# A change to a kernel

A Trainium2 kernel in raw Bass. Each change is traced through the code before it is run; then its result is given, and at the end why.

## The inputs

From the reference program:

~~~python
kernel_name = 'mk_recurrent_d1_jaxref_r8_d03f1b'
_drawn_inputs = setup_inputs
def setup_inputs(seed: int=0):
    np.random.seed(seed)
    _w = jnp.asarray
    def _L0_attn_setup():
        import jax, jax.numpy as jnp
        import numpy as np
        B, SQ, H = (2, 256, 256)
        NH = 16
        HN = H // NH
        key = jax.random.key(seed)
        ks = jax.random.split(key, 6)
        query = jax.random.normal(ks[0], (B, SQ, H), dtype=jnp.float32)
        k_in = jax.random.normal(ks[1], (B, SQ, H), dtype=jnp.float32)
        v_in = jax.random.normal(ks[2], (B, SQ, H), dtype=jnp.float32)
        Wqkv = jax.random.normal(ks[3], (3 * H, H), dtype=jnp.float32) * (1.0 / np.sqrt(H))
        Wproj = jax.random.normal(ks[4], (H, H), dtype=jnp.float32) * (1.0 / np.sqrt(H))
        bproj = jnp.zeros((H,), dtype=jnp.float32)
        return {'query': query, 'key': k_in, 'value': v_in, 'Wqkv': Wqkv, 'Wproj': Wproj, 'bproj': bproj}
    _L0_attn_in = _L0_attn_setup()
    def _L0_ffn_setup():
        import jax, jax.numpy as jnp
        import numpy as np
        L, N, E, H, K = (256, 8, 256, 1024, 8)
        key = jax.random.key(seed)
        ks = jax.random.split(key, 6)
        return {'x': jax.random.normal(ks[0], (L, N, E), dtype=jnp.float32), 'proj1': jax.random.normal(ks[1], (H, E), dtype=jnp.float32) * 0.02, 'proj1_bias': jax.random.normal(ks[2], (H,), dtype=jnp.float32) * 0.02, 'proj2': jax.random.normal(ks[3], (E, H), dtype=jnp.float32) * 0.02, 'proj2_bias': jax.random.normal(ks[4], (E,), dtype=jnp.float32) * 0.02, 'gate_w': jax.random.normal(ks[5], (E, K), dtype=jnp.float32)}
    _L0_ffn_in = _L0_ffn_setup()
    _d = {'L0_attn_query': _L0_attn_in['query'], 'L0_attn_key': _L0_attn_in['key'], 'L0_attn_value': _L0_attn_in['value'], 'L0_attn_Wqkv': _L0_attn_in['Wqkv'], 'L0_attn_Wproj': _L0_attn_in['Wproj'], 'L0_attn_bproj': _L0_attn_in['bproj'], 'L0_ffn_proj1': _L0_ffn_in['proj1'], 'L0_ffn_proj1_bias': _L0_ffn_in['proj1_bias'], 'L0_ffn_proj2': _L0_ffn_in['proj2'], 'L0_ffn_proj2_bias': _L0_ffn_in['proj2_bias'], 'L0_ffn_gate_w': _L0_ffn_in['gate_w']}
    _x0 = _d['L0_attn_query']
    _d['L0_attn_query'] = jax.random.normal(jax.random.fold_in(jax.random.key(seed), 1), (4, 256, 256), dtype=_x0.dtype)
    del _x0
    return _d
def setup_inputs(seed=0):
    import zlib
    import numpy as np
    out = dict(_drawn_inputs(seed))
    spreads = {'L0_attn_bproj': (0.0, 2.0)}
    factors = {'L0_attn_Wqkv': 6.253,
     'L0_attn_Wproj': 6.218,
     'L0_ffn_proj1': 5.661,
     'L0_ffn_proj1_bias': 8.0,
     'L0_ffn_proj2': 4.859,
     'L0_ffn_proj2_bias': 8.0}
    for name, (base, spread) in spreads.items():
        noise = np.random.default_rng([zlib.crc32(name.encode()), seed]).standard_normal(out[name].shape)
        drawn = base * np.exp(spread * noise) if base else spread * noise
        out[name] = jnp.asarray(drawn.astype(out[name].dtype))
    for name, factor in factors.items():
        out[name] = (out[name] * factor).astype(out[name].dtype)
    return out
~~~

## The kernel

This version passes the check below. Parts that the changes do not touch are left out, as marked.

~~~python
import concourse.bass as bass
from concourse import mybir
from contextlib import ExitStack
B, SQ, E = 4, 256, 256
NH, HN = 16, 16
F = 1024
P = 128
TOK = B * SQ
TT = TOK // P
HALF = TOK // 2
KC = E // P
FC = F // P
EPS = 1e-5
SCALE = HN ** -0.5
HP = NH // 2
GROUPS = B * 4
STK = 48
STM = STK + 2
WARM = 6
VW = HN + 1
CHUNKS = (0, 2, 1, 3)
PAIRS = ([(j, b) for half in range(2) for j in range(2) for b in (2 * half, 2 * half + 1)]
         + [(j, b) for j in range(2, 4) for b in range(B)])
def build_order():
    order = [("XT", 0)] + 2 * [("KEEP", 7)]
# ... lines 26 to 30 left out
    ffn = [("F2", u, part) for u in range(TT) for part in range(4)]
    filler = [(("F1", n), 1.9) for n in range(FC)] + [(("V", 1, p), 2) for p in range(2)]
    filler += [(s, 1) for s in ffn[:4 * TT // 2]] + [(("F1", n), 1.9) for n in range(FC, 2 * FC)]
    ffn = ffn[4 * TT // 2:]
    first = 3 * 1.9
    share = (sum(w for _, w in filler) - first) / (len(PAIRS) - 1)
    at = 0
    for n in range(len(PAIRS)):
        while filler and at < first + n * share - 0.5:
            step, w = filler.pop(0)
            order.append(step)
            at += w
        order += [("S", 2 * n), ("S", 2 * n + 1)]
        if n >= 2 and PAIRS[n - 2][1] == B - 1 and PAIRS[n - 2][0] < 3:
            order.append(("MT", PAIRS[n - 2][0]))
    assert not filler
    order += [ffn.pop(0) for _ in range(2)]
    for d in range(GROUPS // 2 - 1):
        g = 2 * d
        order += [("ST", 2 * g), ("ST", 2 * g + 1)]
        if d >= 4:
            order += [("PJ", d - 4, 0), ("PJ", d - 4, 1), ("FIN", d - 4)]
        order += [ffn.pop(0) for _ in range(2)]
        if 2 <= d < 6:
            order.append(("TURN", d % 2, d // 2 - 1))
        if d == 1:
            order.append(("MT", 3))
        order += [("ST", 2 * g + 2), ("ST", 2 * g + 3)]
        if d >= 1:
            order.append(("PV", g - 1))
        order.append(("PV", g))
    assert not ffn
    order.append(("GATE",))
    order += [("ST", 28), ("ST", 29), ("PJ", 3, 0), ("PJ", 3, 1), ("FIN", 3), ("PV", 13),
              ("ST", 30), ("ST", 31), ("PJ", 4, 0), ("PJ", 4, 1), ("PV", 14), ("FIN", 4), ("PV", 15)]
    return order + [("PJ", 5, 0), ("PJ", 5, 1), ("PJ", 6, 0), ("PJ", 7, 0), ("FIN", 5), ("PJ", 6, 1), ("FIN", 6),
                    ("PJ", 7, 1), ("FIN", 7)]
def layer_kernel(nc, x, wqkv, w1, b1, w2, b2, wp, bp, out):
    f32, f32r = mybir.dt.float32, mybir.dt.float32r
    ALU, ACT, AX = mybir.AluOpType, mybir.ActivationFunctionType, mybir.AxisListType
    order = build_order()
    def steps(*kinds):
        return [s for s in order if s[0] in kinds]
    ctx = ExitStack()
    with ctx:
        def sem(name):
            return ctx.enter_context(nc.semaphore(name))
        slab = 53184
        arena = ctx.enter_context(nc.sbuf_tensor("arena", [P, slab], f32))
        base = nc.sbuf_base - slab * 4
        used = [0]
        def at(name, shape, dtype, where=None):
            size = 4
            for n in shape[1:]:
                size *= n
            if where is None:
                where = used[0]
                used[0] += (size + 31) // 32 * 32
                assert used[0] <= slab * 4, (name, used[0])
            return nc.alloc_sbuf_tensor_at(name, shape, dtype, offset=base + where)
        KB = 1024
# ... lines 92 to 99 left out
        PT = at("PT", [P, 4, 2, 2, SQ], f32, stage_at)
# ... lines 101 to 106 left out
        qs = at("qs", [P, HP, TOK], f32r)
# ... lines 108 to 112 left out
        xb = at("xb", [P, TT, E], f32, xTh_at)
        fin = at("fin", [P, 4, E], f32, xTl_at)
# ... lines 115 to 135 left out
        VA = at("VA", [P, TT, NH, VW], f32)
        ident = at("ident", [P, P], f32)
        ones = at("ones", [2, SQ], f32)
        warm = at("warm", [P, HALF // 2], f32, stage_at + 28 * KB)
        cd = at("cd", [P, 2, SQ], f32)
        b1s = at("b1s", [P, FC], f32)
        b2s = at("b2s", [P, E], f32)
        bps = at("bps", [P, E], f32)
        stats = at("stats", [P, TT, 6], f32)
        mv = at("mv", [P, TT, 2], f32)
        veps = at("veps", [P, TT], f32)
        mhalf = at("mhalf", [P, TT], f32)
        rstd = at("rstd", [P, TT], f32)
        negm = at("negm", [P, HP // 2, 2, 2, 2, B], f32)
        mm = at("mm", [2 * HP * 2, 2, 2, P], f32r)
        rc = at("rc", [P, 2, SQ // 32], f32)
        bank = ctx.enter_context(nc.psum_tensor("bank", [P, 8, HALF], f32))
        x_in = [sem(f"x_in{b}") for b in range(B)]
        wqkv_in = [sem(f"wqkv_in{c}") for c in range(3)]
        w1_in, w2_in, wp_in, bias_in = (sem(n) for n in ("w1_in", "w2_in", "wp_in", "bias_in"))
        x_again = sem("x_again")
        stored = [sem(f"stored{u}") for u in range(TT)]
        ident_set, ident_ready, ones_ready, va_ones, mhalf_set = (
            sem(n) for n in ("ident_set", "ident_ready", "ones_ready", "va_ones", "mhalf_set"))
        wqk_hi, wqk_lo, wv_hi, wv_lo, w1_hi, w1_lo, w2_hi, w2_lo = (
            sem(n) for n in ("wqk_hi", "wqk_lo", "wv_hi", "wv_lo", "w1_hi", "w1_lo", "w2_hi", "w2_lo"))
        stats_done, mv_done, veps_done, rstd_done, xn_done = (
            sem(n) for n in ("stats_done", "mv_done", "veps_done", "rstd_done", "xn_done"))
        xt_made, xt_hi, xt_lo = sem("xt_made"), sem("xt_hi"), sem("xt_lo")
        qk_made, qk_hi, qk_lo = sem("qk_made"), sem("qk_hi"), sem("qk_lo")
        v_made, v_out, f1_made, gelu_done = sem("v_made"), sem("v_out"), sem("f1_made"), sem("gelu_done")
        h_hi, h_lo, warm_set = sem("h_hi"), sem("h_lo"), sem("warm_set")
        stacked = [[sem(f"stacked{h}{q}") for q in range(2)] for h in range(2)]
        ones_rows = sem("ones_rows")
        s_made, max_done, st_made, exp_done = sem("s_made"), sem("max_done"), sem("st_made"), sem("exp_done")
        mt_made, m_hi, m_lo = sem("mt_made"), sem("m_hi"), sem("m_lo")
        m_rows = [sem(f"m_rows{j}") for j in range(HP // 2)]
        pv_made, cd_out, rc_done, norm_done = (sem(n) for n in ("pv_made", "cd_out", "rc_done", "norm_done"))
        turned, ct_hi, ct_lo, wp_hi, wp_lo = (sem(n) for n in ("turned", "ct_hi", "ct_lo", "wp_hi", "wp_lo"))
        f2_made, b2_half, yh_done, th_done, gate_done, bg_done, xb_done = (
            sem(n) for n in ("f2_made", "b2_half", "yh_done", "th_done", "gate_done", "bg_done", "xb_done"))
        pj_made, gated, fin_done = sem("pj_made"), sem("gated"), sem("fin_done")
        first_s, late = order.index(("S", 0)), order.index(("F2", TT // 2, 0))
        ring = ("QK", "V", "F1", "MT")
        def banks():
            home, free, taken, turn, count = {}, {}, {}, 0, {}
            for n, s in enumerate(order):
                kind = s[0]
                if kind in ("GATE", "TURN", "FIN", "KEEP") or (kind == "F2" and s[2] > 0) or (kind == "PJ" and s[2] > 0):
                    continue
                if kind == "QA":
                    home[s] = (4 + s[1],)
                    continue
                count[kind] = count.get(kind, 0) + 1
                if kind == "XT":
                    home[s] = (2 * (s[1] % 2), 2 * (s[1] % 2) + 1)
                elif kind == "S":
                    home[s] = (2 * (s[1] % 3), 2 * (s[1] % 3) + 1)
                elif kind == "ST":
                    home[s] = (4, 5) if s[1] % 2 == 0 else (0, 1)
                elif kind == "PV":
                    home[s] = (2 + s[1] % 2,)
                elif s[:2] == ("PJ", TT - 2):
                    home[s] = (4,)
                elif kind == "F2" and s[1] >= TT // 2:
                    home[s] = (7 - s[1] % 2,)
                elif kind == "PJ":
                    home[s] = (6,) if s[1] in (0, 4, 7) else (7,)
                elif (kind in ring and not (kind == "MT" and n > late)) or (kind == "F2" and s[1] < TT // 2):
                    home[s] = (4 + turn % 4,) if n < first_s and kind != "F2" else (6 + turn % 2,)
                    turn += 1
                else:
                    home[s] = (7,)
                free[s] = list(dict.fromkeys(taken[k] for k in home[s] if k in taken))
                done = {"XT": xt_lo, "QK": qk_lo, "V": v_out, "F1": gelu_done, "F2": yh_done, "MT": m_lo, "S": max_done,
                        "ST": exp_done, "PV": cd_out, "PJ": gated}[kind]
                for k in home[s]:
                    taken[k] = (done, count[kind] * (KC if kind == "XT" else 1))
            return home, free
        home, free = banks()
        def bank_of(*s):
            return bank[:, home[s][0], :]
        def exp_of(w):
            return PT[:, w % 6] if w % 6 < 4 else PT_more[:, w % 6 - 4]
        def scores_of(*s):
            return bank[:, home[s][0]:home[s][0] + 2, :].rearrange("p a (q c) -> p a q c", q=2)
        def ctx_of(j):
            return ctxT_last if j == HP // 2 - 1 else ctxT
        def quarter(w, c, q):
            return w[:, c].rearrange("p k (q g r) -> p k q g r", q=2, r=4)[:, :, q]
        def as_loaded(c, q):
            return wqkv_raw[:, c].rearrange("p k (g q r) -> p k g q r", q=2, r=4)[:, :, :, q]
        block = ctx.enter_context(nc.Block())
        @block.sync
        def _(sp):
            x_t = x.rearrange("(b p t) e -> p b (t e)", p=P, t=2)
            out_t = out.rearrange("(b p t) e -> p b t e", p=P, t=2)
            for b in range(2):
                sp.dma_start(xs[:, 2 * b:2 * b + 2, :], x_t[:, b, :]).then_inc(x_in[b], 16)
            for c in range(2):
                sp.dma_start(wqkv_raw[:, c], wqkv[c]).then_inc(wqkv_in[c], 16)
            for b in range(2, B):
                sp.dma_start(xs[:, 2 * b:2 * b + 2, :], x_t[:, b, :]).then_inc(x_in[b], 16)
            sp.dma_start(wqkv_raw[:, 2], wqkv[2]).then_inc(wqkv_in[2], 16)
            sp.dma_start(w1_raw[:], w1).then_inc(w1_in, 16)
            sp.dma_start(w2_raw[:], w2).then_inc(w2_in, 16)
            sp.dma_start(b1s[:], b1).then_inc(bias_in, 16)
# ... lines 243 to 249 left out
            for par in range(2):
                sp.dma_start(ks[64 * par + STK:64 * par + STM, :, :].bitcast(f32)
                             .rearrange("p h (b t) -> p (h b) t", t=SQ),
                             ones[0:2, None, :].to_broadcast([2, HP * B, SQ])).then_inc(ones_rows, 16)
            for q in range(2):
                for h in range(2):
                    cols = slice(h * HALF, (h + 1) * HALF)
                    for i, stack, parts in ((q, qs, (0, 0, 1)), (2 + q, ks, (0, 1, 0))):
                        sp.wait_ge(qk_hi, 4 * h + CHUNKS.index(i) + 1)
                        sp.wait_ge(qk_lo, 4 * h + CHUNKS.index(i) + 1)
                        for n, part in enumerate(parts):
                            for par in range(2):
                                row = 64 * par + n
                                sp.dma_start(stack[row:row + STK:3, 4 * q:4 * q + 4, cols].bitcast(f32),
                                             stage[64 * par:64 * par + 64, h, i, part, :].bitcast(f32)
                                             ).then_inc(stacked[h][q], 16)
            for j in range(HP // 2):
                if j == 3:
                    sp.wait_ge(f1_made, 2 * FC)
                    sp.dma_start(xb[:].rearrange("p (b t) e -> p b (t e)", t=2), x_t).then_inc(x_again, 16)
                sp.wait_ge(m_hi, j + 1)
                sp.wait_ge(m_lo, j + 1)
                for qt in range(2):
                    for part in range(2):
                        rows = qs[STK + part:P:64, 2 * j:2 * j + 2, :].rearrange("a h (b q t) -> a (h b) q t", q=2, t=P)
                        sp.dma_start(rows[:, :, qt, :].bitcast(f32),
                                     mm[qt * NH:(qt + 1) * NH, j % 2, part, :].bitcast(f32)).then_inc(m_rows[j], 16)
            for u in range(TT):
                sp.wait_ge(fin_done, u + 1)
                sp.dma_start(out_t[:, u // 2, u % 2, :],
                             fin[:, u % 4, :]).then_inc(stored[u], 16)
            for u in range(TT):
                sp.wait_ge(stored[u], 16)
        @block.gpsimd
        def _(pool):
            nc.gpsimd.memset(mhalf[:], -0.5).then_inc(mhalf_set, 1)
            nc.gpsimd.memset(ident[:], 0.0).then_inc(ident_set, 1)
            pool.wait_ge(ident_set, 1)
            nc.gpsimd.affine_select(out=ident[:], in_=ident[:], compare_op=ALU.not_equal, fill=1.0, base=0,
                                    pattern=[[-1, P]], channel_multiplier=1).then_inc(ident_ready, 1)
            nc.gpsimd.memset(ones[:], 1.0).then_inc(ones_ready, 1)
            nc.gpsimd.memset(VA[:, :, :, HN:VW], 1.0).then_inc(va_ones, 1)
            def rsqrt(b):
                pool.wait_ge(veps_done, b + 1)
                nc.gpsimd.tensor_tensor(rstd[:, 2 * b:2 * b + 2], veps[:, 2 * b:2 * b + 2],
                                        mhalf[:, 2 * b:2 * b + 2], ALU.pow).then_inc(rstd_done, 1)
            pool.wait_ge(mhalf_set, 1)
            rsqrt(0)
            rsqrt(1)
            pool.wait_ge(wqk_lo, 2)
            pool.wait_ge(xn_done, 4)
            for q in range(2):
                pool.wait_ge(wqk_hi, q + 3)
                nc.gpsimd.tensor_tensor(quarter(wql, 1, q), as_loaded(1, q), quarter(wqh, 1, q).bitcast(f32),
                                        ALU.subtract).then_inc(wqk_lo, 1)
            rsqrt(2)
            pool.wait_ge(xn_done, 6)
            pool.wait_ge(wv_hi, 1)
            nc.gpsimd.tensor_tensor(wql[:, 2], wqkv_raw[:, 2], wqh[:, 2].bitcast(f32), ALU.subtract).then_inc(wv_lo, 1)
            rsqrt(3)
            pool.wait_ge(xn_done, 8)
            for kc in range(KC):
                pool.wait_ge(w1_hi, kc + 1)
                nc.gpsimd.tensor_tensor(w1l[:, kc, :], w1_raw[:, kc, :], w1h[:, kc, :].bitcast(f32),
                                        ALU.subtract).then_inc(w1_lo, 1)
            for q in range(2):
                pool.wait_ge(w2_hi, q + 1)
                fs = slice(4 * q, 4 * q + 4)
                nc.gpsimd.tensor_tensor(w2l[:, fs, :], w2_raw[:, fs, :], w2h[:, fs, :].bitcast(f32),
                                        ALU.subtract).then_inc(w2_lo, 1)
            for n in range(2 * FC):
                pool.wait_ge(h_hi, n + 1)
                nc.gpsimd.tensor_tensor(hTl[:, n % FC, :], hG[:, n % FC, :], hTh[:, n % FC, :].bitcast(f32),
                                        ALU.subtract).then_inc(h_lo, 1)
            pool.wait_ge(wp_hi, 1)
            nc.gpsimd.tensor_tensor(wpl[:], wps[:], wph[:].bitcast(f32), ALU.subtract).then_inc(wp_lo, 1)
            pool.wait_ge(x_again, 16)
            pool.wait_ge(bias_in, 48)
            def add_bias(u):
                pool.wait_ge(gate_done, u + 1)
                if u >= 2:
                    pool.wait_ge(xb_done, u - 1)
                nc.gpsimd.tensor_tensor(bg[:, u % 2, :], gate[:, u, :], bps[:], ALU.mult).then_inc(bg_done, 1)
                pool.wait_ge(bg_done, u + 1)
                nc.gpsimd.tensor_tensor(xb[:, u, :], xb[:, u, :], bg[:, u % 2, :], ALU.add).then_inc(xb_done, 1)
            n_gate = 0
            for s in order[order.index(("ST", 0)):]:
                if s[0] == "TURN":
                    kc, j = s[1:]
                    pool.wait_ge(turned, KC * j + kc + 1)
                    nc.gpsimd.tensor_copy(cTh[:, j % 2, kc, :], ctxT[:, kc, :]).then_inc(ct_hi, 1)
                last = 4 if s == ("ST", 0) else s[1] if s[0] == "F2" and s[2] == 3 else TT if s[0] == "GATE" else 0
                while n_gate < last:
                    add_bias(n_gate)
                    n_gate += 1
        @block.scalar
        def _(act):
            act.wait_ge(warm_set, 1)
            nc.scalar.activation(rc[0:1, 0, 0:1], warm[0:1, 0:1], ACT.Gelu)
            def high_wqk(c):
                act.wait_ge(wqkv_in[c], 16)
                for q in range(2):
                    nc.scalar.activation(quarter(wqh, c, q), as_loaded(c, q), ACT.Copy).then_inc(wqk_hi, 1)
            high_wqk(0)
            n_qk = n_v = n_f1 = n_mt = 0
            for s in order:
                if s[0] == "XT":
                    b = s[1]
                    act.wait_ge(xt_made, b + 1)
                    for kc in range(KC):
                        nc.scalar.activation(xTh[:, kc, b * SQ:(b + 1) * SQ], bank[:, home[("XT", b)][kc], 0:SQ],
                                             ACT.Copy).then_inc(xt_hi, 1)
                    if b == 0:
                        high_wqk(1)
                        act.wait_ge(wqkv_in[2], 16)
                        nc.scalar.activation(wqh[:, 2], wqkv_raw[:, 2], ACT.Copy).then_inc(wv_hi, 1)
                elif s[0] == "QK":
                    h, i = s[1:]
                    act.wait_ge(qk_made, n_qk + 1)
                    nc.scalar.activation(stage[:, h, i, 0, :], bank_of(*s), ACT.Copy,
                                         scale=SCALE if i < 2 else 1.0).then_inc(qk_hi, 1)
                    n_qk += 1
                    if n_qk in (2, 4):
                        act.wait_ge(w1_in, 16)
                        kc = n_qk // 2 - 1
                        nc.scalar.activation(w1h[:, kc, :], w1_raw[:, kc, :], ACT.Copy).then_inc(w1_hi, 1)
# ... lines 376 to 380 left out
                elif s[0] == "V":
# ... lines 382 to 384 left out
                    nc.scalar.activation(VA[:, tt:tt + 2, :, 0:HN],
                                         bank_of(*s).rearrange("p (t n d) -> p t n d", t=2, d=HN),
                                         ACT.Copy).then_inc(v_out, 1)
                    n_v += 1
                elif s[0] == "F1":
                    f = s[1] % FC
                    if n_f1 == 0:
                        act.wait_ge(bias_in, 48)
                        act.wait_ge(xt_made, B)
                    if n_f1 == FC:
                        act.wait_ge(f2_made, TT // 2)
                    if n_f1 == FC + 6:
                        act.wait_ge(wp_in, 128)
                        act.wait_ge(stacked[1][0], 192)
                        act.wait_ge(stacked[1][1], 192)
                        nc.scalar.activation(wph[:], wps[:], ACT.Copy).then_inc(wp_hi, 1)
                    act.wait_ge(f1_made, n_f1 + 1)
                    nc.scalar.activation(hG[:, f, :], bank_of(*s), ACT.Gelu,
                                         bias=b1s[:, f:f + 1]).then_inc(gelu_done, 1)
                    n_f1 += 1
                    act.wait_ge(gelu_done, n_f1)
                    nc.scalar.activation(hTh[:, f, :], hG[:, f, :], ACT.Copy).then_inc(h_hi, 1)
                elif s[0] == "MT":
                    if s[1] >= 2:
                        act.wait_ge(m_rows[s[1] - 2], 64)
                    act.wait_ge(mt_made, n_mt + 1)
                    nc.scalar.activation(mm[:, s[1] % 2, 0, :], bank_of(*s)[0:2 * HP * 2, 0:P], ACT.Copy).then_inc(m_hi, 1)
                    n_mt += 1
                elif s[0] == "ST":
                    w = s[1]
                    act.wait_ge(st_made, w + 1)
                    if w < 4:
                        act.wait_ge(stacked[0][0], 192)
                        act.wait_ge(stacked[0][1], 192)
                    if w in (4, 5):
                        act.wait_ge(f1_made, 2 * FC)
                    if w >= 6:
                        act.wait_ge(pv_made, (w - 6) // 2 + 1)
                    nc.scalar.activation(exp_of(w), scores_of(*s), ACT.Exp).then_inc(exp_done, 1)
                elif s[0] == "F2" and s[2] == 3:
                    u = s[1]
                    act.wait_ge(yh_done, u + 1)
                    if u >= 2:
                        act.wait_ge(gate_done, u - 1)
                    nc.scalar.activation(th[:, u % 2, :], yh[:, u % 2, :], ACT.Tanh).then_inc(th_done, 1)
        @block.vector
        def _(dve):
            def norm_stats(b):
                dve.wait_ge(x_in[b], 16)
                for t in (2 * b, 2 * b + 1):
                    nc.vector.bn_stats(stats[:, t, :], xs[:, t, :]).then_inc(stats_done, 1)
            def norm_eps(b):
                for t in (2 * b, 2 * b + 1):
                    dve.wait_ge(stats_done, t + 1)
                    nc.vector.bn_aggr(mv[:, t, :], stats[:, t, :]).then_inc(mv_done, 1)
                dve.wait_ge(mv_done, 2 * b + 2)
                nc.vector.tensor_scalar_add(veps[:, 2 * b:2 * b + 2], mv[:, 2 * b:2 * b + 2, 1],
                                            EPS).then_inc(veps_done, 1)
            def norm_apply(b):
                dve.wait_ge(rstd_done, b + 1)
                for t in (2 * b, 2 * b + 1):
                    nc.vector.tensor_scalar(xs[:, t, :], xs[:, t, :], mv[:, t, 0:1], rstd[:, t:t + 1],
                                            ALU.subtract, ALU.mult).then_inc(xn_done, 1)
            def finish_gate(u):
                dve.wait_ge(yh_done, u + 1)
                dve.wait_ge(th_done, u + 1)
                nc.vector.scalar_tensor_tensor(gate[:, u, :], th[:, u % 2, :], 1.0, yh[:, u % 2, :],
                                               ALU.add, ALU.mult).then_inc(gate_done, 1)
            nc.vector.memset(warm[:], 0.0).then_inc(warm_set, 1)
            norm_stats(0)
            norm_eps(0)
            norm_stats(1)
            norm_apply(0)
            norm_eps(1)
            for q in range(2):
                dve.wait_ge(wqk_hi, q + 1)
                nc.vector.tensor_tensor(quarter(wql, 0, q), as_loaded(0, q), quarter(wqh, 0, q).bitcast(f32),
                                        ALU.subtract).then_inc(wqk_lo, 1)
            n_qk = n_mt = 0
            for s in order:
                if s[0] == "XT":
                    b = s[1]
                    cols = slice(b * SQ, (b + 1) * SQ)
                    for kc in range(KC):
                        dve.wait_ge(xt_hi, KC * b + kc + 1)
                        nc.vector.tensor_tensor(xTl[:, kc, cols], bank[:, home[("XT", b)][kc], 0:SQ],
                                                xTh[:, kc, cols].bitcast(f32), ALU.subtract).then_inc(xt_lo, 1)
                    if b == 0:
                        norm_apply(1)
# ... lines 474 to 479 left out
                elif s[0] == "QK":
                    h, i = s[1:]
                    dve.wait_ge(qk_hi, n_qk + 1)
                    nc.vector.scalar_tensor_tensor(stage[:, h, i, 1, :], bank_of(*s),
                                                   SCALE if i < 2 else 1.0, stage[:, h, i, 0, :].bitcast(f32),
                                                   ALU.mult, ALU.subtract).then_inc(qk_lo, 1)
                    n_qk += 1
                    if n_qk == 1:
                        norm_apply(3)
                elif s == ("F1", 4):
                    dve.wait_ge(bias_in, 48)
                    nc.vector.tensor_scalar(b2s[:], b2s[:], 0.5, None, ALU.mult).then_inc(b2_half, 1)
                elif s[0] == "S":
                    j, b = PAIRS[s[1] // 2]
                    dve.wait_ge(s_made, s[1] + 1)
                    nc.vector.tensor_reduce(negm[:, j, :, :, s[1] % 2, b].rearrange("p q a -> p a q"), scores_of(*s),
                                            axis=AX.X, op=ALU.max, negate=True).then_inc(max_done, 1)
                elif s[0] == "MT":
                    dve.wait_ge(m_hi, n_mt + 1)
                    nc.vector.tensor_tensor(mm[:, s[1] % 2, 1, :], bank_of(*s)[0:2 * HP * 2, 0:P],
                                            mm[:, s[1] % 2, 0, :].bitcast(f32), ALU.subtract).then_inc(m_lo, 1)
                    n_mt += 1
                elif s[0] == "PV":
                    g = s[1]
                    j, b = divmod(g, B)
                    kc, odd = divmod(b, 2)
                    dve.wait_ge(pv_made, g + 1)
                    if g == 0:
                        dve.wait_ge(stacked[1][0], 192)
                        dve.wait_ge(stacked[1][1], 192)
                    if g >= 2:
                        dve.wait_ge(norm_done, g - 1)
                    nc.vector.transpose(cd[:, g % 2, :], bank_of(*s)[:, 0:SQ]).then_inc(cd_out, 1)
                    tv = cd[:, g % 2, :].rearrange("p (c r) -> p c r", r=32)
                    dve.wait_ge(cd_out, g + 1)
                    nc.vector.reciprocal(rc[:, g % 2], tv[:, :, HN]).then_inc(rc_done, 1)
                    dve.wait_ge(rc_done, g + 1)
                    if j >= 1:
# ... lines 518 to 527 left out
                elif s[0] == "F2" and s[2] == 3:
# ... lines 529 to 535 left out
                    nc.vector.scalar_tensor_tensor(yh[:, u % 2, :], bank_of("F2", u, 0)[:, 0:E], 0.5, b2s[:],
                                                   ALU.mult, ALU.add).then_inc(yh_done, 1)
                    if u >= 1:
                        finish_gate(u - 1)
                elif s[0] == "GATE":
                    finish_gate(TT - 1)
                elif s[0] == "TURN":
                    kc, j = s[1:]
                    dve.wait_ge(ct_hi, KC * j + kc + 1)
                    nc.vector.tensor_tensor(cTl[:, j % 2, kc, :], ctxT[:, kc, :],
                                            cTh[:, j % 2, kc, :].bitcast(f32), ALU.subtract).then_inc(ct_lo, 1)
                elif s[0] == "PJ" and s[2] == KC - 1:
                    u = s[1]
                    dve.wait_ge(pj_made, u + 1)
                    dve.wait_ge(gate_done, u + 1)
                    if u >= 4:
                        dve.wait_ge(stored[u - 4], 16)
                    nc.vector.tensor_tensor(fin[:, u % 4, :], bank_of("PJ", u, 0)[:, 0:E], gate[:, u, :],
                                            ALU.mult).then_inc(gated, 1)
                elif s[0] == "FIN":
                    u = s[1]
                    dve.wait_ge(gated, u + 1)
                    dve.wait_ge(xb_done, u + 1)
                    nc.vector.tensor_tensor(fin[:, u % 4, :], fin[:, u % 4, :], xb[:, u, :], ALU.add).then_inc(fin_done, 1)
        @block.tensor
        def _(pe):
            def product(dst, lhs, rhs, chunks, first=True, last=True, rhs_hi=None, lhs_lo=None, rhs_lo=None,
                        passes=((0, 0), (1, 0), (0, 1))):
                todo = [(kc, a, b) for a, b in passes for kc in chunks]
                for n, (kc, a, b) in enumerate(todo):
                    if rhs_hi and (a, b) == (0, 0):
                        pe.wait_ge(rhs_hi[0], rhs_hi[1] + kc + 1)
                    if rhs_lo and (a, b) == (0, 1):
                        pe.wait_ge(rhs_lo[0], rhs_lo[1] + kc + 1)
                    if lhs_lo and (a, b, kc) == (1, 0, chunks[0]):
                        pe.wait_ge(*lhs_lo)
                    m = nc.tensor.matmul(dst, lhs(kc, a), rhs(kc, b), start=first and n == 0,
                                         stop=last and n == len(todo) - 1)
                return m
            def wait_free(s):
                for done, value in free[s]:
                    pe.wait_ge(done, value)
            def warm_up():
                for _ in range(WARM):
                    nc.tensor.matmul(bank[:, 7, 0:HALF // 2], warm[:, 0:P], warm[:], start=True, stop=True)
            def project(s, at, width, **passes):
                i = s[2]
                cols = slice(at, at + width)
                seen = KC * (cols.stop // SQ - 1)
                return product(bank_of(*s)[:, at % HALF:at % HALF + width],
                               lambda kc, a: (wqh, wql)[a][:, i // 2, kc, (i % 2) * P:(i % 2 + 1) * P],
                               lambda kc, a: (xTh, xTl)[a][:, kc, cols], range(KC),
                               rhs_hi=(xt_hi, seen), lhs_lo=(wqk_lo, i + 1), rhs_lo=(xt_lo, seen), **passes)
# ... lines 589 to 591 left out
            for s in order:
# ... lines 593 to 598 left out
                            last = nc.tensor.transpose(bank[:, home[("XT", b)][kc], 0:SQ][:, t * P:(t + 1) * P],
                                                       xs[:, 2 * b + t, kc * P:(kc + 1) * P], ident[:])
# ... lines 601 to 623 left out
                elif s[0] == "F1":
                    h, f = divmod(s[1], FC)
                    pe.wait_ge(w1_hi, 2)
                    wait_free(s)
                    product(bank_of(*s),
# ... lines 629 to 631 left out
                elif s[0] == "S":
                    j, b = PAIRS[s[1] // 2]
                    hp = 2 * j + s[1] % 2
                    if s[1] % 2 == 0 and (j, b) in ((0, 0), (0, 2), (2, 0), (2, 2)):
                        pe.wait_ge(stacked[b // 2][j // 2], 192)
                    wait_free(s)
                    for qt in range(2):
                        for par in range(2):
                            rows = slice(64 * par, 64 * par + STK)
                            c = b * SQ + qt * P
                            last = nc.tensor.matmul(scores_of(*s)[:, par, qt, :], qs[rows, hp, c:c + P],
                                                    ks[rows, hp, b * SQ:(b + 1) * SQ], start=True, stop=True)
                    last.then_inc(s_made, 1)
                elif s[0] == "MT":
                    j = s[1]
                    pe.wait_ge(max_done, 2 * (PAIRS.index((j, B - 1)) + 1))
                    wait_free(s)
                    nc.tensor.transpose(bank_of(*s)[0:2 * HP * 2, 0:P], negm[:, j].rearrange("p q a h b -> p (q a h b)"),
                                        ident[:]).then_inc(mt_made, 1)
                elif s[0] == "ST":
                    j, b = divmod(s[1] // 2, B)
                    hp = 2 * j + s[1] % 2
                    if b == 0 and s[1] % 2 == 0:
                        pe.wait_ge(m_rows[j], 64)
                        pe.wait_ge(ones_rows, 32)
                    wait_free(s)
                    for kt in range(2):
                        for par in range(2):
                            rows = slice(64 * par, 64 * par + STM)
                            c = b * SQ + kt * P
                            last = nc.tensor.matmul(scores_of(*s)[:, par, kt, :], ks[rows, hp, c:c + P],
                                                    qs[rows, hp, b * SQ:(b + 1) * SQ], start=True, stop=True)
                    last.then_inc(st_made, 1)
                elif s[0] == "F2":
                    u, part = s[1:]
                    fs = range(2 * part, 2 * part + 2)
                    c = (u % 4) * P
                    pe.wait_ge(h_lo, FC * (u // 4) + fs[-1] + 1)
                    if part == 0:
                        pe.wait_ge(w2_lo, 2)
                        wait_free(s)
                    m = product(bank_of("F2", u, 0)[:, 0:E],
# ... lines 674 to 701 left out
                        last = nc.tensor.matmul(bank_of("PJ", u, 0)[:, 0:E], ctx_of(j)[:, kc, qt * P:(qt + 1) * P],
                                                wps[:, kc, :], start=kc == 0, stop=kc == KC - 1)
# ... lines 704 to 712 left out
def kernel(**inputs):
# ... lines 714 to 721 left out
    def chunks(wt):
        return np.ascontiguousarray(wt.reshape(-1, P, wt.shape[1]).transpose(1, 0, 2))
# ... lines 724 to 735 left out
    args = [nc.dram_tensor(n, v.shape, f32, kind="ExternalInput").ap() for n, v in arrays.items()]
    out = nc.dram_tensor("out", (TOK, E), f32, kind="ExternalOutput").ap()
# ... lines 738 to 741 left out
~~~

## The check

Each version is built for the chip and then run in the instruction-level simulator with its race detector on. The run must end, and the outputs must be finite and agree with the reference within bounds. A version can fail by a data race, a semaphore race, a deadlock, NaN or inf, wrong values, a read of memory that it has not written, or a refusal by the build. The simulator fills memory that was never written with NaN and refuses most reads of bytes that still belong to an earlier tile. The race detector takes semaphore waits and drains, with what follows from them, as order. Queue order serves between TensorE's matmuls and transposes, except in the row-tile case below; on another engine it does not order a compute instruction's write after an earlier compute instruction's read, whatever the distance. It also counts as data races, when nothing orders them, two engines on one PSUM bank and 32-partition quadrant, reads included; two matmuls from different row tiles of one tiling mode into one bank and quadrant; and two Pool instructions in which different Q7 cores both read or both write the same 16 partitions, the cores being counted from each operand's start partition. A wait on an engine's compute instruction covers its earlier compute instructions. Most reads of SBUF or PSUM bytes last written under another tensor's name are refused, padding included.

## Change 1, to the kernel above

~~~diff
--- before.py
+++ after.py
@@ -41,20 +41,19 @@
             order.append(step)
             at += w
         order += [("S", 2 * n), ("S", 2 * n + 1)]
-        if n >= 2 and PAIRS[n - 2][1] == B - 1 and PAIRS[n - 2][0] < 3:
-            order.append(("MT", PAIRS[n - 2][0]))
     assert not filler
+    for j in range(HP // 2):
+        order.insert(order.index(("S", 2 * PAIRS.index((j, B - 1)) + 1)) + 1, ("MT", j))
     order += [ffn.pop(0) for _ in range(2)]
     for d in range(GROUPS // 2 - 1):
         g = 2 * d
         order += [("ST", 2 * g), ("ST", 2 * g + 1)]
         if d >= 4:
             order += [("PJ", d - 4, 0), ("PJ", d - 4, 1), ("FIN", d - 4)]
-        order += [ffn.pop(0) for _ in range(2)]
+        parts = [ffn.pop(0) for _ in range((3, 2, 2, 2, 1, 2, 2)[d])]
+        order += parts
         if 2 <= d < 6:
             order.append(("TURN", d % 2, d // 2 - 1))
-        if d == 1:
-            order.append(("MT", 3))
         order += [("ST", 2 * g + 2), ("ST", 2 * g + 3)]
         if d >= 1:
             order.append(("PV", g - 1))
@@ -146,8 +145,9 @@
         veps = at("veps", [P, TT], f32)
         mhalf = at("mhalf", [P, TT], f32)
         rstd = at("rstd", [P, TT], f32)
-        negm = at("negm", [P, HP // 2, 2, 2, 2, B], f32)
-        mm = at("mm", [2 * HP * 2, 2, 2, P], f32r)
+        negm = at("negm", [P, HP // 2, 2, 2, B, 2], f32)
+        mt = at("mt", [P, HP // 2, 32], f32)
+        mm = at("mm", [P, HP // 2, 2, 32], f32r)
         rc = at("rc", [P, 2, SQ // 32], f32)
         bank = ctx.enter_context(nc.psum_tensor("bank", [P, 8, HALF], f32))
         x_in = [sem(f"x_in{b}") for b in range(B)]
@@ -168,20 +168,19 @@
         stacked = [[sem(f"stacked{h}{q}") for q in range(2)] for h in range(2)]
         ones_rows = sem("ones_rows")
         s_made, max_done, st_made, exp_done = sem("s_made"), sem("max_done"), sem("st_made"), sem("exp_done")
-        mt_made, m_hi, m_lo = sem("mt_made"), sem("m_hi"), sem("m_lo")
+        mt_done, m_hi, m_lo = sem("mt_done"), sem("m_hi"), sem("m_lo")
         m_rows = [sem(f"m_rows{j}") for j in range(HP // 2)]
         pv_made, cd_out, rc_done, norm_done = (sem(n) for n in ("pv_made", "cd_out", "rc_done", "norm_done"))
         turned, ct_hi, ct_lo, wp_hi, wp_lo = (sem(n) for n in ("turned", "ct_hi", "ct_lo", "wp_hi", "wp_lo"))
         f2_made, b2_half, yh_done, th_done, gate_done, bg_done, xb_done = (
             sem(n) for n in ("f2_made", "b2_half", "yh_done", "th_done", "gate_done", "bg_done", "xb_done"))
-        pj_made, gated, fin_done = sem("pj_made"), sem("gated"), sem("fin_done")
-        first_s, late = order.index(("S", 0)), order.index(("F2", TT // 2, 0))
-        ring = ("QK", "V", "F1", "MT")
+        pj_made, gated, fin_done, fin_pool = sem("pj_made"), sem("gated"), sem("fin_done"), sem("fin_pool")
+        first_s = order.index(("S", 0))
         def banks():
             home, free, taken, turn, count = {}, {}, {}, 0, {}
             for n, s in enumerate(order):
                 kind = s[0]
-                if kind in ("GATE", "TURN", "FIN", "KEEP") or (kind == "F2" and s[2] > 0) or (kind == "PJ" and s[2] > 0):
+                if kind in ("MT", "GATE", "TURN", "FIN", "KEEP") or (kind == "F2" and s[2] > 0) or (kind == "PJ" and s[2] > 0):
                     continue
                 if kind == "QA":
                     home[s] = (4 + s[1],)
@@ -201,16 +200,14 @@
                     home[s] = (7 - s[1] % 2,)
                 elif kind == "PJ":
                     home[s] = (6,) if s[1] in (0, 4, 7) else (7,)
-                elif (kind in ring and not (kind == "MT" and n > late)) or (kind == "F2" and s[1] < TT // 2):
-                    home[s] = (4 + turn % 4,) if n < first_s and kind != "F2" else (6 + turn % 2,)
+                else:
+                    home[s] = (4 + turn % 4,) if n < first_s and kind == "QK" else (6 + turn % 2,)
                     turn += 1
-                else:
-                    home[s] = (7,)
-                free[s] = list(dict.fromkeys(taken[k] for k in home[s] if k in taken))
-                done = {"XT": xt_lo, "QK": qk_lo, "V": v_out, "F1": gelu_done, "F2": yh_done, "MT": m_lo, "S": max_done,
+                free[s] = list(dict.fromkeys(w for k in home[s] for w in taken.get(k, ())))
+                done = {"XT": xt_lo, "QK": qk_lo, "V": v_out, "F1": gelu_done, "F2": yh_done, "S": max_done,
                         "ST": exp_done, "PV": cd_out, "PJ": gated}[kind]
                 for k in home[s]:
-                    taken[k] = (done, count[kind] * (KC if kind == "XT" else 1))
+                    taken[k] = [(done, count[kind] * (KC if kind == "XT" else 1))]
             return home, free
         home, free = banks()
         def bank_of(*s):
@@ -269,13 +266,16 @@
                     sp.dma_start(xb[:].rearrange("p (b t) e -> p b (t e)", t=2), x_t).then_inc(x_again, 16)
                 sp.wait_ge(m_hi, j + 1)
                 sp.wait_ge(m_lo, j + 1)
-                for qt in range(2):
+                for m in range(4):
                     for part in range(2):
-                        rows = qs[STK + part:P:64, 2 * j:2 * j + 2, :].rearrange("a h (b q t) -> a (h b) q t", q=2, t=P)
-                        sp.dma_start(rows[:, :, qt, :].bitcast(f32),
-                                     mm[qt * NH:(qt + 1) * NH, j % 2, part, :].bitcast(f32)).then_inc(m_rows[j], 16)
+                        rows = qs[STK + part:P:64, 2 * j:2 * j + 2, :].rearrange("a h (g t) -> a (h g) t", t=P)
+                        sp.dma_start(rows[:, :, 32 * m:32 * m + 32].bitcast(f32),
+                                     mm[32 * m:32 * m + 32, j, part, :].bitcast(f32)).then_inc(m_rows[j], 16)
             for u in range(TT):
-                sp.wait_ge(fin_done, u + 1)
+                if u in (4, 5):
+                    sp.wait_ge(fin_pool, u - 3)
+                else:
+                    sp.wait_ge(fin_done, u + 1 if u < 4 else u - 1)
                 sp.dma_start(out_t[:, u // 2, u % 2, :],
                              fin[:, u % 4, :]).then_inc(stored[u], 16)
             for u in range(TT):
@@ -317,12 +317,23 @@
                 fs = slice(4 * q, 4 * q + 4)
                 nc.gpsimd.tensor_tensor(w2l[:, fs, :], w2_raw[:, fs, :], w2h[:, fs, :].bitcast(f32),
                                         ALU.subtract).then_inc(w2_lo, 1)
+            def split_maxima(j):
+                pool.wait_ge(mt_done, j + 1)
+                nc.gpsimd.tensor_copy(mm[:, j, 0, :], mt[:, j, :]).then_inc(m_hi, 1)
+                pool.wait_ge(m_hi, j + 1)
+                nc.gpsimd.tensor_tensor(mm[:, j, 1, :], mt[:, j, :], mm[:, j, 0, :].bitcast(f32),
+                                        ALU.subtract).then_inc(m_lo, 1)
             for n in range(2 * FC):
+                if n == FC:
+                    split_maxima(0)
+                    split_maxima(1)
                 pool.wait_ge(h_hi, n + 1)
                 nc.gpsimd.tensor_tensor(hTl[:, n % FC, :], hG[:, n % FC, :], hTh[:, n % FC, :].bitcast(f32),
                                         ALU.subtract).then_inc(h_lo, 1)
             pool.wait_ge(wp_hi, 1)
             nc.gpsimd.tensor_tensor(wpl[:], wps[:], wph[:].bitcast(f32), ALU.subtract).then_inc(wp_lo, 1)
+            split_maxima(2)
+            split_maxima(3)
             pool.wait_ge(x_again, 16)
             pool.wait_ge(bias_in, 48)
             def add_bias(u):
@@ -338,6 +349,11 @@
                     kc, j = s[1:]
                     pool.wait_ge(turned, KC * j + kc + 1)
                     nc.gpsimd.tensor_copy(cTh[:, j % 2, kc, :], ctxT[:, kc, :]).then_inc(ct_hi, 1)
+                if s in (("FIN", 4), ("FIN", 5)):
+                    u = s[1]
+                    pool.wait_ge(gated, u + 1)
+                    pool.wait_ge(xb_done, u + 1)
+                    nc.gpsimd.tensor_tensor(fin[:, u % 4, :], fin[:, u % 4, :], xb[:, u, :], ALU.add).then_inc(fin_pool, 1)
                 last = 4 if s == ("ST", 0) else s[1] if s[0] == "F2" and s[2] == 3 else TT if s[0] == "GATE" else 0
                 while n_gate < last:
                     add_bias(n_gate)
@@ -351,7 +367,7 @@
                 for q in range(2):
                     nc.scalar.activation(quarter(wqh, c, q), as_loaded(c, q), ACT.Copy).then_inc(wqk_hi, 1)
             high_wqk(0)
-            n_qk = n_v = n_f1 = n_mt = 0
+            n_qk = n_v = n_f1 = 0
             for s in order:
                 if s[0] == "XT":
                     b = s[1]
@@ -404,12 +420,6 @@
                     n_f1 += 1
                     act.wait_ge(gelu_done, n_f1)
                     nc.scalar.activation(hTh[:, f, :], hG[:, f, :], ACT.Copy).then_inc(h_hi, 1)
-                elif s[0] == "MT":
-                    if s[1] >= 2:
-                        act.wait_ge(m_rows[s[1] - 2], 64)
-                    act.wait_ge(mt_made, n_mt + 1)
-                    nc.scalar.activation(mm[:, s[1] % 2, 0, :], bank_of(*s)[0:2 * HP * 2, 0:P], ACT.Copy).then_inc(m_hi, 1)
-                    n_mt += 1
                 elif s[0] == "ST":
                     w = s[1]
                     act.wait_ge(st_made, w + 1)
@@ -460,7 +470,7 @@
                 dve.wait_ge(wqk_hi, q + 1)
                 nc.vector.tensor_tensor(quarter(wql, 0, q), as_loaded(0, q), quarter(wqh, 0, q).bitcast(f32),
                                         ALU.subtract).then_inc(wqk_lo, 1)
-            n_qk = n_mt = 0
+            n_qk = 0
             for s in order:
                 if s[0] == "XT":
                     b = s[1]
@@ -492,13 +502,12 @@
                 elif s[0] == "S":
                     j, b = PAIRS[s[1] // 2]
                     dve.wait_ge(s_made, s[1] + 1)
-                    nc.vector.tensor_reduce(negm[:, j, :, :, s[1] % 2, b].rearrange("p q a -> p a q"), scores_of(*s),
+                    nc.vector.tensor_reduce(negm[:, j, :, s[1] % 2, b, :], scores_of(*s),
                                             axis=AX.X, op=ALU.max, negate=True).then_inc(max_done, 1)
                 elif s[0] == "MT":
-                    dve.wait_ge(m_hi, n_mt + 1)
-                    nc.vector.tensor_tensor(mm[:, s[1] % 2, 1, :], bank_of(*s)[0:2 * HP * 2, 0:P],
-                                            mm[:, s[1] % 2, 0, :].bitcast(f32), ALU.subtract).then_inc(m_lo, 1)
-                    n_mt += 1
+                    j = s[1]
+                    dve.wait_ge(max_done, 2 * (PAIRS.index((j, B - 1)) + 1))
+                    nc.vector.transpose(mt[:, j, :], negm[:, j].rearrange("p a h b q -> p (a h b q)")).then_inc(mt_done, 1)
                 elif s[0] == "PV":
                     g = s[1]
                     j, b = divmod(g, B)
@@ -552,7 +561,7 @@
                         dve.wait_ge(stored[u - 4], 16)
                     nc.vector.tensor_tensor(fin[:, u % 4, :], bank_of("PJ", u, 0)[:, 0:E], gate[:, u, :],
                                             ALU.mult).then_inc(gated, 1)
-                elif s[0] == "FIN":
+                elif s[0] == "FIN" and s[1] not in (4, 5):
                     u = s[1]
                     dve.wait_ge(gated, u + 1)
                     dve.wait_ge(xb_done, u + 1)
@@ -642,17 +651,11 @@
                             last = nc.tensor.matmul(scores_of(*s)[:, par, qt, :], qs[rows, hp, c:c + P],
                                                     ks[rows, hp, b * SQ:(b + 1) * SQ], start=True, stop=True)
                     last.then_inc(s_made, 1)
-                elif s[0] == "MT":
-                    j = s[1]
-                    pe.wait_ge(max_done, 2 * (PAIRS.index((j, B - 1)) + 1))
-                    wait_free(s)
-                    nc.tensor.transpose(bank_of(*s)[0:2 * HP * 2, 0:P], negm[:, j].rearrange("p q a h b -> p (q a h b)"),
-                                        ident[:]).then_inc(mt_made, 1)
                 elif s[0] == "ST":
                     j, b = divmod(s[1] // 2, B)
                     hp = 2 * j + s[1] % 2
                     if b == 0 and s[1] % 2 == 0:
-                        pe.wait_ge(m_rows[j], 64)
+                        pe.wait_ge(m_rows[j], 128)
                         pe.wait_ge(ones_rows, 32)
                     wait_free(s)
                     for kt in range(2):
~~~

### Trace

1. Hunks in order.
- build_order: MT j goes right after the last S of (j, 3). F2 parts per d become 3,2,2,2,1,2,2. MT 3's old place is removed.
- Buffers: `negm` reordered to (a,h,b,q), new `mt` [P,4,32], `mm` now [P,4,2,32].
- Semaphores: `mt_made` becomes `mt_done`; `fin_pool` is new.
- banks(): MT has no bank, only QK uses 4..7 before the first S, and `taken` holds lists.
- SP: eight m_rows DMAs per j; stores of u=4,5 wait on `fin_pool`.
- Pool: `split_maxima`, FIN 4 and FIN 5. ACT: MT removed. DVE: reduce output, MT transpose, fewer FINs. PE: MT removed, m_rows threshold 128.

2. Order and counts. PAIRS puts (0,3), (1,3), (2,3), (3,3) at 5, 7, 11, 15, so MT follows S11, S15, S23, S31. The second half of ffn has 16 parts. Two are popped first, then 3+2+2+2+1+2+2 = 14, so `assert not ffn` holds. By d: (4,2)(4,3)(5,0); (5,1)(5,2); (5,3)(6,0); (6,1)(6,2); (6,3); (7,0)(7,1); (7,2)(7,3).

3. Do open F2 groups meet PJ in a bank? F2 4,5,6,7 use 7,6,7,6. F2 5 opens in d=0 after F2 4 has ended, and in the other bank. At d=4 PJ 0 takes bank 6 while F2 6 is open in 7. At d=5 PJ 1 takes 7 after (6,3) at d=4, and F2 7 then opens in 6. At d=6 PJ 2 takes 7 with F2 7 open in 6. No group is broken, and `wait_free` brings in the last reader.

4. Banks. QK keeps `4 + turn % 4`, and `turn` still advances for V and F1, so its homes before the first S stay as they were. V and F1 there now use 6 or 7. Each gets in `free` the bank's last tracked user (`qk_lo`, `v_out` or `gelu_done`). F1 0..2 precede S0, since the first loop stops at `at` = 5.7. S2 and S5 on (4,5) wait on whatever QK or S was recorded there. QA is not recorded; its order lines are left out, so no fault can be shown there. Without MT, 6/7 alternates among F1, V and F2 of u<4. One list entry per bank suffices because each user waits for the previous one.

5. Is the maxima layout right? `scores_of` reduced over X gives [P, a, q]. The output `negm[:, j, :, s[1] % 2, b, :]` is also [P, a, q]. DVE's transpose works in 32x32 blocks, as the Trainium skill's VectorE page says. So mt[32m+r, j, c] = negm[32m+c, j, r], with r = (a h b q). The destination `"a h (g t) -> a (h g) t"` has g = 8 = (b q). It has 2 x 16 rows and slice 32m..32m+31, holding tokens 32m+c of tile q. For r = 0, m = 3 it is partition 48, head pair 2j, batch 0, tokens 96..127, which is what mt row 96 holds. Partition stepping is in dim 0 alone (48+part, 112+part), and (h g) merges at stride 128 since TOK = 8*128. 2*16*32 equals 32*32.

6. Ordering of the maxima. DVE waits `max_done` at 12, 16, 24, 32 before the transposes, which closes the same-engine read of `negm`. Pool waits `mt_done` j+1, copies, waits `m_hi` j+1, then subtracts. All Pool operands are SBUF and start at partition 0, so each Q7 core keeps its own partitions. SP waits `m_hi` and `m_lo`. Eight DMAs of 16 give 128, the value PE waits for. The semaphore is per j, so no intermediate total can be mistaken.

7. Does removing ACT's `m_rows` wait expose reuse of `mm`? Each j has its own slice of `mt` and `mm`, written once. The old `j % 2` reuse is gone. Space: `mm` falls from 2048 to 1024 bytes and `mt` adds 512, so less of the arena is used.

8. Is the f32r operand still rounded before the matmul? Pool `tensor_copy` and subtract both write the f32r `mm`, and DMA moves those bytes with a bitcast on both sides. High plus low still carry the maximum.

9. Deadlock at Pool's n = 8? Pool waits there for MT 1, hence S15. Filler before S14 is popped while `at` < 5.7 + 7*2.98 - 0.5, about 26.06. That gives F1 0..7, both V and seven F2 parts. Those F2 parts need `h_lo` at most 8, posted for n = 0..7 before the split. S14 and S15 need stacked DMAs and `max_done`. F1 8 comes later, so the wait ends.

10. Later splits. `split_maxima(2)` and `(3)` follow `wp_hi`, raised by ACT at n_f1 = 14, and all sixteen `h_lo`. MT 3 needs S31, which needs nothing later from Pool. SP issues the `x_again` DMA at j = 3 after `m_hi` 3 and `m_lo` 3, and Pool posts those before it waits `x_again`. No cycle. Of the `m_rows`, ST0 needs only m_rows[0].

11. Pool at ST0 runs add_bias 0..3, needing `gate_done` 4. DVE posts it at (4,3), reached after ST0 and ST1 on PE, neither depending on those additions. For (5,3), Pool needs `gate_done` 5, and DVE's `finish_gate(4)` runs at that same step. ACT at (6,3) needs `gate_done` 5 as well, already raised. TURN(0,0) at d=2 still follows PV 2.

12. FIN 4 and 5 on Pool. It waits `gated` 5 or 6 and `xb_done` 5 or 6; add_bias reaches 8 at GATE, earlier in the order. DVE wrote fin slot 0 or 1 after `stored[u-4]`, and Pool reads after `gated`. SP uses `fin_pool` 1 and 2. DVE's `fin_done` goes 0,1,2,3,6,7, so u=6 waits 5 and u=7 waits 6, as `u - 1` gives. No wait can be met by another slot's increment.

13. Lost transitive order. ACT loses its PE and m_rows waits at MT, and DVE loses `m_hi`. Do exps over `stage` rest on those? ACT waits stacked[0][0] and stacked[0][1] at 192 for w<4, `f1_made` 16 for w=4,5 and `pv_made` later. `xb` over `xTh` rests on `f1_made` 16 in SP. DVE's first `cd` work waits stacked[1]. PV and F2 bodies on DVE are partly left out, so nothing is inferred from them.

14. Weighing: no fault is established. The riskiest new access is the eight-way DMA of `mm` into qs rows 48, 49, 112, 113, with its layout change. It is closed by `pe.wait_ge(m_rows[j], 128)` and the index match of step 5. The remaining doubt lies in the left-out QA and aliasing lines. The forecast is a pass.

Verdict before the run: it passes the check (chance of passing: 85 in 100).

### Result

The version passed the check.

## Why change 1 passed

A near version failed with a data race:

~~~text
PsumBankConflict: PSUM bank conflict (core 0): DVE READ(bank) and the earlier PE WRITE(bank) both use PSUM bank 7, partitions 0-31, and nothing orders them: the earlier instruction is PE instruction #305 and engine DVE is only synchronized with PE instructions through #304.
Prior Instruction I-1495 :  PE Matmult wait:S[max_done]>=12 out=[dt.float32@bank_set+3840:[[4096, 32], [1, 128]]] in=[dt.float32@ident_84_set:[[128, 128], [1, 128]], dt.float32@negm_96_set:[[128, 128], [1, 32]]] start_tensor_calc=True stop_tensor_calc=True is_transpose=True tile_size=(128, 32) tile_position=(0, 0)  update:S[mt_made]++1
[cut]
~~~

From that version to this one (the hunks that bear on the fault; 7 others are left out):

~~~diff
--- before.py
+++ after.py
@@ -43,6 +43,6 @@
         order += [("S", 2 * n), ("S", 2 * n + 1)]
     assert not filler
-    for j in range(2):
-        order.insert(order.index(("F2", 2 * j + 1, 3)) + 1, ("MT", j))
+    for j in range(HP // 2):
+        order.insert(order.index(("S", 2 * PAIRS.index((j, B - 1)) + 1)) + 1, ("MT", j))
     order += [ffn.pop(0) for _ in range(2)]
     for d in range(GROUPS // 2 - 1):
@@ -182,5 +181,5 @@
             for n, s in enumerate(order):
                 kind = s[0]
-                if kind in ("GATE", "TURN", "FIN", "KEEP") or (kind == "F2" and s[2] > 0) or (kind == "PJ" and s[2] > 0):
+                if kind in ("MT", "GATE", "TURN", "FIN", "KEEP") or (kind == "F2" and s[2] > 0) or (kind == "PJ" and s[2] > 0):
                     continue
                 if kind == "QA":
@@ -202,14 +201,12 @@
                 elif kind == "PJ":
                     home[s] = (6,) if s[1] in (0, 4, 7) else (7,)
-                elif kind == "MT":
-                    home[s] = home[("F2", (1, 3, 4, 4)[s[1]], 0)]
                 else:
                     home[s] = (4 + turn % 4,) if n < first_s and kind == "QK" else (6 + turn % 2,)
                     turn += 1
-                free[s] = [] if kind == "MT" else list(dict.fromkeys(w for k in home[s] for w in taken.get(k, ())))
-                done = {"XT": xt_lo, "QK": qk_lo, "V": v_out, "F1": gelu_done, "F2": yh_done, "MT": m_lo, "S": max_done,
+                free[s] = list(dict.fromkeys(w for k in home[s] for w in taken.get(k, ())))
+                done = {"XT": xt_lo, "QK": qk_lo, "V": v_out, "F1": gelu_done, "F2": yh_done, "S": max_done,
                         "ST": exp_done, "PV": cd_out, "PJ": gated}[kind]
                 for k in home[s]:
-                    taken[k] = (taken[k] if kind == "MT" else []) + [(done, count[kind] * (KC if kind == "XT" else 1))]
+                    taken[k] = [(done, count[kind] * (KC if kind == "XT" else 1))]
             return home, free
         home, free = banks()
@@ -218,6 +215,4 @@
         def exp_of(w):
             return PT[:, w % 6] if w % 6 < 4 else PT_more[:, w % 6 - 4]
-        def turn_of(j):
-            return bank_of("MT", j)[0:2 * HP * 2, E + (j == 3) * P:][:, 0:P]
         def scores_of(*s):
             return bank[:, home[s][0]:home[s][0] + 2, :].rearrange("p a (q c) -> p a q c", q=2)
@@ -272,9 +267,9 @@
                 sp.wait_ge(m_hi, j + 1)
                 sp.wait_ge(m_lo, j + 1)
-                for qt in range(2):
+                for m in range(4):
                     for part in range(2):
-                        rows = qs[STK + part:P:64, 2 * j:2 * j + 2, :].rearrange("a h (b q t) -> a (h b) q t", q=2, t=P)
-                        sp.dma_start(rows[:, :, qt, :].bitcast(f32),
-                                     mm[qt * NH:(qt + 1) * NH, j % 2, part, :].bitcast(f32)).then_inc(m_rows[j], 16)
+                        rows = qs[STK + part:P:64, 2 * j:2 * j + 2, :].rearrange("a h (g t) -> a (h g) t", t=P)
+                        sp.dma_start(rows[:, :, 32 * m:32 * m + 32].bitcast(f32),
+                                     mm[32 * m:32 * m + 32, j, part, :].bitcast(f32)).then_inc(m_rows[j], 16)
             for u in range(TT):
                 if u in (4, 5):
@@ -323,5 +318,14 @@
                 nc.gpsimd.tensor_tensor(w2l[:, fs, :], w2_raw[:, fs, :], w2h[:, fs, :].bitcast(f32),
                                         ALU.subtract).then_inc(w2_lo, 1)
+            def split_maxima(j):
+                pool.wait_ge(mt_done, j + 1)
+                nc.gpsimd.tensor_copy(mm[:, j, 0, :], mt[:, j, :]).then_inc(m_hi, 1)
+                pool.wait_ge(m_hi, j + 1)
+                nc.gpsimd.tensor_tensor(mm[:, j, 1, :], mt[:, j, :], mm[:, j, 0, :].bitcast(f32),
+                                        ALU.subtract).then_inc(m_lo, 1)
             for n in range(2 * FC):
+                if n == FC:
+                    split_maxima(0)
+                    split_maxima(1)
                 pool.wait_ge(h_hi, n + 1)
                 nc.gpsimd.tensor_tensor(hTl[:, n % FC, :], hG[:, n % FC, :], hTh[:, n % FC, :].bitcast(f32),
@@ -503,11 +503,10 @@
                     j, b = PAIRS[s[1] // 2]
                     dve.wait_ge(s_made, s[1] + 1)
-                    nc.vector.tensor_reduce(negm[:, j, :, :, s[1] % 2, b].rearrange("p q a -> p a q"), scores_of(*s),
+                    nc.vector.tensor_reduce(negm[:, j, :, s[1] % 2, b, :], scores_of(*s),
                                             axis=AX.X, op=ALU.max, negate=True).then_inc(max_done, 1)
                 elif s[0] == "MT":
-                    dve.wait_ge(m_hi, n_mt + 1)
-                    nc.vector.tensor_tensor(mm[:, s[1] % 2, 1, :], turn_of(s[1]),
-                                            mm[:, s[1] % 2, 0, :].bitcast(f32), ALU.subtract).then_inc(m_lo, 1)
-                    n_mt += 1
+                    j = s[1]
+                    dve.wait_ge(max_done, 2 * (PAIRS.index((j, B - 1)) + 1))
+                    nc.vector.transpose(mt[:, j, :], negm[:, j].rearrange("p a h b q -> p (a h b q)")).then_inc(mt_done, 1)
                 elif s[0] == "PV":
                     g = s[1]
@@ -653,15 +652,9 @@
                                                     ks[rows, hp, b * SQ:(b + 1) * SQ], start=True, stop=True)
                     last.then_inc(s_made, 1)
-                elif s[0] == "MT":
-                    j = s[1]
-                    pe.wait_ge(max_done, 2 * (PAIRS.index((j, B - 1)) + 1))
-                    wait_free(s)
-                    nc.tensor.transpose(turn_of(s[1]), negm[:, j].rearrange("p q a h b -> p (q a h b)"),
-                                        ident[:]).then_inc(mt_made, 1)
                 elif s[0] == "ST":
                     j, b = divmod(s[1] // 2, B)
                     hp = 2 * j + s[1] % 2
                     if b == 0 and s[1] % 2 == 0:
-                        pe.wait_ge(m_rows[j], 64)
+                        pe.wait_ge(m_rows[j], 128)
                         pe.wait_ge(ones_rows, 32)
                     wait_free(s)
~~~

Most exposed was where the row maxima are turned. The skill page and the checker's rule agree: two engines on one PSUM bank and quadrant need an order, reads included, whatever the columns.

In the near version PE turned them into an F2 bank: `home[s] = home[("F2", (1, 3, 4, 4)[s[1]], 0)]`, with `free[s] = []` for MT. `max_done>=12` identifies MT 0. Offset 3840 is 7*512 + 256, so the write went to bank 7 from column E, beside F2 1's columns 0..255. MT 0 stood directly after `("F2", 1, 3)`. The message has DVE ordered with PE only through #304, while the transpose is #305. The DVE read is not named; likely it is the `yh` read of `bank_of("F2", u, 0)[:, 0:E]` for u = 1, whose `f2_made` wait would sit among left-out lines. Different columns do not help.

The passing version has no such write. `nc.vector.transpose(mt[:, j, :], ...)` goes from SBUF to SBUF after `max_done`, MT is skipped in `banks()`, and Pool splits `mt` after `mt_done`. The layout holds: mt[32m+r, j, c] = negm[32m+c, j, r], r running over (a h b q), matches the eight DMAs, whose 128 PE awaits. In the kernel before change 1, MT 0 to 2 took their own turns in the bank list, MT 3 had bank 7, and each called `wait_free(s)`.

The trace in hindsight. The forecast was right. Steps 4 to 6 decided it: MT leaves the banks, the 32x32 turn matches the DMA rows, and each reader waits. Step 9 closed the new wait in Pool's loop; recounted, the limit before S14 is 5.7 + 7*2.98 - 0.5 = 26.06, which pops seven F2 parts needing `h_lo` at most 8. Steps 4 and 13 met left-out lines (QA's order, parts of DVE's PV and F2 bodies) and left them open; the pass settles them for the simulator, and says nothing about a chip.

To carry over. When a small PE result is put into or taken out of a PSUM bank that another group uses, check every engine's read of that bank and quadrant for an order against the new write, even at disjoint columns. When the turn moves to 32x32 blocks, rederive the row and token index of each DMA.
